# A change to a kernel

A Trainium2 kernel in raw Bass. Each change is traced through the code before it is run; then its result is given, and at the end why.

## The inputs

From the reference program:

~~~python
kernel_name = 'mk_cond_resid_d2_seqx_r2_fda650'
_drawn_inputs = setup_inputs
def setup_inputs(seed: int=0):
    np.random.seed(seed)
    _w = jnp.asarray
    def _rec_inputs():
        import jax
        import jax.numpy as jnp
        _rk = jax.random.key(seed)
        x = -0.000125 + 0.9999 * jax.random.normal(jax.random.fold_in(_rk, 1), (32, 512, 512), jnp.float32)
        _lenS = 512 - jax.random.randint(jax.random.fold_in(_rk, 7), (32,), 0, max(1, 512 // 4) + 1, jnp.int32)
        _lenS2 = 512 - jax.random.randint(jax.random.fold_in(_rk, 8), (32,), 0, max(1, 512 // 4) + 1, jnp.int32)
        cond_1024 = 0.00513981 + 1.0024 * jax.random.normal(jax.random.fold_in(_rk, 11), (32, 512), jnp.float32)
        return (x, cond_1024)
    x, cond_1024 = _rec_inputs()
    def _L0_cond_setup():
        import jax, jax.numpy as jnp
        import numpy as np
        IN_FEATURES = 512
        OUT_FEATURES = 512
        BATCH = 32
        SEQ = 512
        EPS = 1e-08
        key = jax.random.key(seed)
        k1, k2, k3 = jax.random.split(key, 3)
        Efou = jax.random.normal(k1, (BATCH, SEQ, IN_FEATURES), dtype=jnp.float32)
        y = jax.random.normal(k2, (BATCH, IN_FEATURES), dtype=jnp.float32)
        weight = jax.random.normal(k3, (IN_FEATURES, OUT_FEATURES), dtype=jnp.float32)
        return {'Efou': Efou, 'y': y, 'weight': weight}
    _L0_cond_all = _L0_cond_setup()
    _L0_cond_in = {k: v for k, v in _L0_cond_all.items() if k in ('weight',)}
    del _L0_cond_all
    def _L1_cond_setup():
        import jax, jax.numpy as jnp
        import numpy as np
        N, T, D, H = (64, 256, 512, 512)
        key = jax.random.key(seed)
        k1, k2, k3, k4 = jax.random.split(key, 4)
        x = jax.random.normal(k1, (N, T, D), dtype=jnp.float32)
        h0 = jax.random.normal(k2, (N, H), dtype=jnp.float32)
        Wx = jax.random.normal(k3, (D, H), dtype=jnp.float32) / jnp.sqrt(jnp.float32(D))
        Wh = jax.random.normal(k4, (H, H), dtype=jnp.float32) / jnp.sqrt(jnp.float32(H))
        b = jnp.zeros((H,), dtype=jnp.float32)
        return {'x': x, 'h0': h0, 'Wx': Wx, 'Wh': Wh, 'b': b}
    _L1_cond_all = _L1_cond_setup()
    _L1_cond_in = {k: v for k, v in _L1_cond_all.items() if k in ('Wx', 'Wh', 'b')}
    del _L1_cond_all
    return {'x': x, 'cond_1024': cond_1024, 'L0_cond_weight': _L0_cond_in['weight'], 'L1_cond_Wx': _L1_cond_in['Wx'], 'L1_cond_Wh': _L1_cond_in['Wh'], 'L1_cond_b': _L1_cond_in['b']}
def setup_inputs(seed=0):
    import zlib
    import numpy as np
    out = dict(_drawn_inputs(seed))
    spreads = {'L1_cond_b': (0.0, 0.1)}
    factors = {}
    for name, (base, spread) in spreads.items():
        noise = np.random.default_rng([zlib.crc32(name.encode()), seed]).standard_normal(out[name].shape)
        drawn = base * np.exp(spread * noise) if base else spread * noise
        out[name] = jnp.asarray(drawn.astype(out[name].dtype))
    for name, factor in factors.items():
        out[name] = (out[name] * factor).astype(out[name].dtype)
    return out
~~~

## The kernel

This version passes the check below.

~~~python
from contextlib import ExitStack
import concourse.bass as bass
from concourse import mybir
F32 = mybir.dt.float32
F32R = mybir.dt.float32r
ALU = mybir.AluOpType
ACT = mybir.ActivationFunctionType
G = 32
NJ = 4
NC = 4
STEPS = 16
QT = 4
NQ = STEPS // QT
DMA = 16
EPS = 1e-8
def build(nc, x, cond, w0, wx, wh, bias, out):
    B, SEQ, D = x.shape
    assert B == G and D == NJ * 128 and SEQ % (2 * STEPS) == 0
    NB = SEQ // STEPS
    COLS = STEPS * B
    SCALE = 1.0 / float(D) ** 0.5
    x_rows = x.rearrange("b t (j c) -> j b t c", j=NJ)
    out_rows = out.rearrange("b t (j c) -> j b t c", j=NJ)
    cond_rows = cond.rearrange("b (j c) -> j b c", j=NJ)
    def weight_rows(w):
        return w.rearrange("(j k p) n -> j p k n", j=NJ, k=NC)
    with ExitStack() as ctx:
        def sb(name, shape, dt=F32):
            return ctx.enter_context(nc.sbuf_tensor(name, shape, dt))
        def bank(name):
            return ctx.enter_context(nc.psum_tensor(name, [128, 512], F32))
        def sem(name):
            return ctx.enter_context(nc.semaphore(name))
        w0_sb = sb("w0_sb", [128, NC, D])
        w0_sq = sb("w0_sq", [128, NC, D])
        wx_sb = sb("wx_sb", [128, NC, D])
        wh_sb = sb("wh_sb", [128, NC, D])
        cond_r = sb("cond_r", [128, 128])
        ys = sb("ys", [128, NC, B])
        ys2 = sb("ys2", [128, NC, B])
        dem = sb("dem", [128, NC, B])
        dem_s = sb("dem_s", [128, 128])
        dem_0 = sb("dem_0", [128, 128])
        dem_q = sb("dem_q", [128, 128])
        table_probe = sb("table_probe", [128, 2])
        bias_r = sb("bias_r", [128, 128])
        bias_t = sb("bias_t", [128, NC, G])
        x_in = sb("x_in", [128, 2, STEPS, 128])
        x_t = sb("x_t", [128, 2, NC, STEPS, B])
        xs = sb("xs", [128, NC, STEPS, B])
        yd = sb("yd", [128, 2, STEPS, B])
        x1_t = sb("x1_t", [128, 2, NC, STEPS, B])
        xwb_t = sb("xwb_t", [128, 2, COLS])
        xwb = sb("xwb", [128, 2, STEPS, 128])
        h_r = sb("h_r", [128, 2, 128])
        h_t = sb("h_t", [128, STEPS, NC, B])
        o_t = sb("o_t", [128, 2, QT * 128])
        o_r = sb("o_r", [128, NQ, QT, 128])
        z = [bank(f"z{i}") for i in range(2)]
        y_ps = [bank(f"y_ps{i}") for i in range(2)]
        xw_ps = [bank(f"xw_ps{i}") for i in range(4)]
        cond_in = sem("cond_in")
        bias_in = sem("bias_in")
        w0_in = sem("w0_in")
        wx_in = sem("wx_in")
        wh_in = sem("wh_in")
        bias_clear = sem("bias_clear")
        probe_clear = sem("probe_clear")
        probe_rooted = sem("probe_rooted")
        cond_turned = sem("cond_turned")
        ys_done = sem("ys_done")
        dem_step = sem("dem_step")
        w0_squared = sem("w0_squared")
        dem_summed = sem("dem_summed")
        dem_root = sem("dem_root")
        bias_done = sem("bias_done")
        x_loaded = [sem(f"x_loaded{i}") for i in range(2)]
        x_turned = sem("x_turned")
        xs_scaled = sem("xs_scaled")
        y_done = sem("y_done")
        yd_done = sem("yd_done")
        x1_done = sem("x1_done")
        xw_done = sem("xw_done")
        xwb_done = sem("xwb_done")
        xwb_turned = sem("xwb_turned")
        z_product = sem("z_product")
        z_summed = sem("z_summed")
        h_done = sem("h_done")
        h_turned = sem("h_turned")
        o_summed = sem("o_summed")
        o_turned = sem("o_turned")
        o_stored = [sem(f"o_stored{q}") for q in range(NQ)]
        def blk(n, k=0):
            return (n[0], n[1] + k)
        def par(n):
            return n[1] % 2
        def upto(rate, n, c):
            return 2 * rate * n[0] + (rate * n[1] + c)
        def pairs(n):
            return n[0] + n[1] // 2
        def exists(n):
            return not isinstance(n[0], int) or 0 <= 2 * n[0] + n[1] < NB
        def is_block_0(n):
            return isinstance(n[0], int) and 2 * n[0] + n[1] == 0
        def y_bank(m, c):
            return xw_ps[c] if is_block_0(m) and c >= 2 else y_ps[c % 2]
        def is_early(m, what):
            if what is scale_x:
                return is_block_0(m) or is_block_0(blk(m, -1))
            return what is sum_x1 and is_block_0(m)
        def wait(eng, semaphore, count):
            if not isinstance(count, int) or count > 0:
                eng.wait_ge(semaphore, count)
        def schedule(window, first=-2):
            for n in range(first, NB):
                window((0, n))
        def scale_x(eng, m, c):
            if c == 0:
                eng.wait_ge(x_turned, upto(NQ, m, NQ))
                wait(eng, y_done, upto(NC, m, 0))
            eng.tensor_tensor(xs[:, c], x_t[:, par(m), c],
                              ys[:, c:c + 1, :].broadcast_to([128, STEPS, B]), ALU.mult).then_inc(xs_scaled, 1)
        def sum_x1(eng, m, c):
            eng.wait_ge(yd_done, upto(NC, m, c + 1))
            if c == 0:
                wait(eng, o_summed, upto(NQ, m, -NQ))
            eng.tensor_tensor(x1_t[:, par(m), c], yd[:, c % 2], x_t[:, par(m), c],
                              ALU.add).then_inc(x1_done, 1)
        block = ctx.enter_context(nc.Block())
        @block.sync
        def _(sp):
            def load(m):
                if not exists(m):
                    return
                wait(sp, x_turned, upto(NQ, m, -NQ))
                start = 2 * STEPS * m[0] + STEPS * m[1]
                for j in range(NJ):
                    sp.dma_start(x_in[G * j:G * j + G, par(m)],
                                 x_rows[j][:, bass.ds(start, STEPS), :]).then_inc(x_loaded[par(m)], DMA)
            def store(m, q):
                if not exists(m):
                    return
                wait(sp, o_turned, upto(NQ, m, q + 1))
                start = 2 * STEPS * m[0] + (STEPS * m[1] + QT * q)
                for j in range(NJ):
                    sp.dma_start(out_rows[j][:, bass.ds(start, QT), :],
                                 o_r[G * j:G * j + G, q]).then_inc(o_stored[q], DMA)
            load((0, 0))
            for j in range(NJ):
                sp.dma_start(cond_r[G * j:G * j + G, :], cond_rows[j]).then_inc(cond_in, DMA)
            sp.wait_ge(x_loaded[0], NJ * DMA)
            for j in range(NJ):
                sp.dma_start(wx_sb[G * j:G * j + G], weight_rows(wx)[j]).then_inc(wx_in, DMA)
            sp.wait_ge(bias_clear, 1)
            sp.dma_start(bias_r[0:128:G, :], bias.rearrange("(j c) -> j c", j=NJ)).then_inc(bias_in, DMA)
            def window(n):
                load(blk(n, 3))
                if is_block_0(blk(n, 2)):
                    for j in range(NJ):
                        sp.dma_start(wh_sb[G * j:G * j + G], weight_rows(wh)[j]).then_inc(wh_in, DMA)
                store(blk(n, -1), NQ - 1)
                for q in range(NQ - 1):
                    store(n, q)
            schedule(window)
            store((0, NB - 1), NQ - 1)
            for q in range(NQ):
                sp.wait_ge(o_stored[q], NJ * DMA * NB)
        @block.scalar
        def _(act):
            act.wait_ge(probe_clear, 1)
            nc.scalar.activation(table_probe[:, 0:1], table_probe[:, 0:1], ACT.Sqrt).then_inc(probe_rooted, 1)
            for j in range(NJ):
                act.dma_start(w0_sb[G * j:G * j + G], weight_rows(w0)[j]).then_inc(w0_in, DMA)
            def tanh(n, t):
                act.wait_ge(z_summed, upto(STEPS, n, t + 1))
                nc.scalar.activation(h_r[:, t % 2], z[t % 2][:, 0:128], ACT.Tanh).then_inc(h_done, 1)
            def add_bias(m, c):
                act.wait_ge(xw_done, upto(NC, m, c + 1))
                wait(act, xwb_turned, upto(NC, m, c - 1))
                nc.scalar.activation(xwb_t[:, c % 2], xw_ps[c][:, :], ACT.Identity,
                                     bias=bias_t[:, c, 0:1]).then_inc(xwb_done, 1)
            def window(n):
                next_ = blk(n, 1)
                fills = {10: [(add_bias, next_, 0)], 11: [(add_bias, next_, 1)],
                         12: [(add_bias, next_, 2)], 14: [(add_bias, next_, 3)]}
                for t in range(STEPS):
                    if exists(n):
                        tanh(n, t)
                    for what, m, c in fills.get(t, []):
                        if exists(m):
                            what(m, c)
            act.wait_ge(w0_in, NJ * DMA)
            for k in range(NC):
                nc.scalar.activation(w0_sq[:, k], w0_sb[:, k], ACT.Square).then_inc(w0_squared, 1)
            act.wait_ge(dem_step, 1)
            nc.scalar.activation(dem_0[:, :], dem_s[:, :], ACT.Sqrt).then_inc(dem_root, 1)
            act.wait_ge(probe_rooted, 1)
            nc.scalar.activation(table_probe[:, 1:2], table_probe[:, 0:1], ACT.Tanh)
            act.wait_ge(bias_done, 1)
            schedule(window, first=-1)
        @block.gpsimd
        def _(pool):
            def sum_out(pool, m, q):
                pool.wait_ge(h_turned, upto(STEPS, m, QT * q + QT + 1))
                wait(pool, o_turned, upto(NQ, m, q - 1))
                nc.gpsimd.tensor_tensor(
                    o_t[:, q % 2].rearrange("p (t c b) -> p c t b", t=QT, c=NC),
                    h_t[:, QT * q:QT * q + QT].rearrange("p t c b -> p c t b"),
                    x1_t[:, par(m), :, QT * q:QT * q + QT, :], ALU.add).then_inc(o_summed, 1)
            def window(n):
                ahead, next_, last = blk(n, 2), blk(n, 1), blk(n, -1)
                order = [(sum_out, last, 3), (sum_x1, next_, 0), (sum_x1, next_, 1),
                         (sum_out, n, 0), (sum_x1, next_, 2), (sum_x1, next_, 3),
                         (scale_x, ahead, 0), (scale_x, ahead, 1), (sum_out, n, 1),
                         (scale_x, ahead, 2), (scale_x, ahead, 3), (sum_out, n, 2)]
                for what, m, c in order:
                    if exists(m) and not is_early(m, what):
                        what(pool, m, c)
            pool.wait_ge(ys_done, 1)
            schedule(window, first=-1)
            sum_out(pool, (0, NB - 1), NQ - 1)
        @block.vector
        def _(dve):
            def turn_x(m, q):
                if q == 0:
                    dve.wait_ge(x_loaded[par(m)], (pairs(m) + 1) * (NJ * DMA))
                    wait(dve, x1_done, upto(NC, m, -NC))
                nc.vector.transpose(
                    x_t[:, par(m), :, QT * q:QT * q + QT, :].rearrange("p c t b -> p t c b"),
                    x_in[:, par(m), QT * q:QT * q + QT, :]).then_inc(x_turned, 1)
            def scale_y(m, c):
                dve.wait_ge(y_done, upto(NC, m, c + 1))
                bank = y_bank(m, c)
                wait(dve, x1_done, upto(NC, m, c - 1))
                nc.vector.tensor_tensor(yd[:, c % 2], bank[:, :].rearrange("p (t b) -> p t b", b=B),
                                        dem[:, c:c + 1, :].broadcast_to([128, STEPS, B]), ALU.mult).then_inc(yd_done, 1)
            def turn_xwb(m, c):
                dve.wait_ge(xwb_done, upto(NC, m, c + 1))
                nc.vector.transpose(xwb[:, par(m), :, G * c:G * c + G],
                                    xwb_t[:, c % 2].rearrange("p (t b) -> p t b", b=B)).then_inc(xwb_turned, 1)
            def turn_out(m, q):
                dve.wait_ge(o_summed, upto(NQ, m, q + 1))
                wait(dve, o_stored[q], upto(NJ * DMA, m, 0))
                nc.vector.transpose(o_r[:, q].rearrange("p t c -> p (t c)"),
                                    o_t[:, q % 2]).then_inc(o_turned, 1)
            def chain(n, t):
                dve.wait_ge(z_product, upto(STEPS, n, t + 1))
                if t == 0:
                    dve.wait_ge(xwb_turned, upto(NC, n, NC))
                nc.vector.tensor_tensor(z[t % 2][:, 0:128], z[t % 2][:, 0:128], xwb[:, par(n), t],
                                        ALU.add).then_inc(z_summed, 1)
                dve.wait_ge(h_done, upto(STEPS, n, t + 1))
                if t % QT == 0:
                    wait(dve, o_summed, upto(NQ, n, t // QT + 1 - NQ))
                nc.vector.transpose(h_t[:, t].rearrange("p c b -> p (c b)"), h_r[:, t % 2]).then_inc(h_turned, 1)
            def window(n):
                ahead, next_, last = blk(n, 2), blk(n, 1), blk(n, -1)
                fills = {0: (scale_y, next_, 0), 2: (scale_y, next_, 1), 4: (scale_y, next_, 2),
                         6: (scale_y, next_, 3), 1: (turn_x, ahead, 0), 3: (turn_x, ahead, 1),
                         5: (turn_x, ahead, 2), 7: (turn_x, ahead, 3), 10: (turn_xwb, next_, 0),
                         11: (turn_xwb, next_, 1), 13: (turn_xwb, next_, 2), 15: (turn_xwb, next_, 3),
                         8: (turn_out, last, 3), 9: (turn_out, n, 0), 12: (turn_out, n, 1),
                         14: (turn_out, n, 2)}
                for t in range(STEPS):
                    if exists(n):
                        chain(n, t)
                    what, m, c = fills[t]
                    if exists(m):
                        what(m, c)
            nc.vector.memset(bias_r[:, :], 0.0).then_inc(bias_clear, 1)
            nc.vector.memset(table_probe[:, :], 0.0).then_inc(probe_clear, 1)
            dve.wait_ge(cond_in, NJ * DMA)
            h_start = h_t[:, STEPS - 1].rearrange("p c b -> p (c b)")
            nc.vector.transpose(h_start, cond_r[:, :]).then_inc(h_turned, 1)
            dve.wait_ge(h_turned, 1)
            ys_flat = ys[:, :, :].rearrange("p c b -> p (c b)")
            nc.vector.tensor_scalar(ys_flat, h_start, SCALE, None, ALU.mult).then_inc(ys_done, 1)
            dve.wait_ge(ys_done, 1)
            nc.vector.tensor_tensor(ys2[:, :, :], ys[:, :, :], ys[:, :, :], ALU.mult).then_inc(ys_done, 1)
            first, second = (0, 0), (0, 1)
            for q in range(NQ):
                turn_x(first, q)
            for c in range(NC):
                scale_x(dve, first, c)
            dve.wait_ge(bias_in, DMA)
            nc.vector.transpose(bias_t[:, :, :].rearrange("p c b -> p (c b)"), bias_r[:, :]).then_inc(bias_done, 1)
            dve.wait_ge(dem_summed, 1)
            nc.vector.tensor_scalar(dem_s[:, :], xw_ps[0][:, 0:128], EPS, None, ALU.add).then_inc(dem_step, 1)
            dve.wait_ge(dem_root, 1)
            nc.vector.reciprocal(dem_0[:, :], dem_0[:, :]).then_inc(dem_step, 1)
            dve.wait_ge(dem_step, 2)
            nc.vector.tensor_tensor(dem_q[:, :], dem_0[:, :], dem_0[:, :], ALU.mult).then_inc(dem_step, 1)
            dve.wait_ge(dem_step, 3)
            nc.vector.tensor_tensor(dem_q[:, :], dem_q[:, :], dem_s[:, :], ALU.mult).then_inc(dem_step, 1)
            dve.wait_ge(dem_step, 4)
            nc.vector.tensor_scalar(dem_q[:, :], dem_q[:, :], -0.5, 1.5, ALU.mult, ALU.add).then_inc(dem_step, 1)
            dve.wait_ge(dem_step, 5)
            nc.vector.tensor_tensor(dem_q[:, :], dem_0[:, :], dem_q[:, :], ALU.mult).then_inc(dem_step, 1)
            dve.wait_ge(dem_step, 6)
            nc.vector.transpose(dem[:, :, :].rearrange("p c b -> p (c b)"), dem_q[:, :]).then_inc(dem_step, 1)
            dve.wait_ge(dem_step, 7)
            scale_y(first, 0)
            sum_x1(dve, first, 0)
            turn_x(second, 0)
            for c in range(1, NC):
                scale_y(first, c)
                sum_x1(dve, first, c)
                turn_x(second, c)
            for c in range(NC):
                scale_x(dve, second, c)
                turn_xwb(first, c)
            schedule(window, first=0)
            turn_out((0, NB - 1), NQ - 1)
        @block.tensor
        def _(pe):
            def product(ps, w, a, c, k):
                for j in range(NJ):
                    mm = nc.tensor.matmul(ps[G * j:G * j + G, :], w[:, k, 128 * j + G * c:128 * j + G * c + G], a,
                                          start=(k == 0), stop=(k == NC - 1))
                return mm
            def y_chunk(m, c):
                if y_bank(m, c) is y_ps[c % 2]:
                    wait(pe, yd_done, upto(NC, m, c - 1))
                for k in range(NC):
                    if c == 0:
                        pe.wait_ge(xs_scaled, upto(NC, m, k + 1))
                    mm = product(y_bank(m, c), w0_sb, xs[:, k].rearrange("p t b -> p (t b)"), c, k)
                    if k == NC - 1:
                        mm.then_inc(y_done, 1)
                    yield
            def xw_chunks(m, parts):
                for c, k in parts:
                    if c == 0:
                        pe.wait_ge(x1_done, upto(NC, m, k + 1))
                        if is_block_0(m) and k == 0:
                            pe.wait_ge(wx_in, NJ * DMA)
                    if k == 0:
                        wait(pe, xwb_done, upto(NC, m, c - 3))
                        if is_block_0(m) and c >= 2:
                            pe.wait_ge(yd_done, c + 1)
                    mm = product(xw_ps[c], wx_sb, x1_t[:, par(m), k].rearrange("p t b -> p (t b)"), c, k)
                    if k == NC - 1:
                        mm.then_inc(xw_done, 1)
                    yield
            def chain(n, t):
                pe.wait_ge(h_turned, upto(STEPS, n, t + 1))
                if is_block_0(n) and t == 0:
                    pe.wait_ge(wh_in, NJ * DMA)
                for k in range(NC):
                    for j in range(NJ):
                        mm = nc.tensor.matmul(z[t % 2][G * j:G * j + G, 0:128], h_t[:, (t - 1) % STEPS, k],
                                              wh_sb[:, k, 128 * j:128 * j + 128], start=(k == 0), stop=(k == NC - 1))
                mm.then_inc(z_product, 1)
            XW_PARTS = [(0, 0), (0, 1), (1, 0), (1, 1), (0, 2), (1, 2), (0, 3), (1, 3)] + \
                       [(c, k) for c in (2, 3) for k in range(NC)]
            PER_STEP = 2 * NC * NC // STEPS
            WARM = 1
            def keep_warm(count):
                for _ in range(count):
                    for j in range(NJ):
                        nc.tensor.matmul(y_ps[0][G * j:G * j + G, :], w0_sb[:, 0, G * j:G * j + G],
                                         xs[:, 0].rearrange("p t b -> p (t b)"), start=True, stop=True)
            def fill(n):
                ahead, next_ = blk(n, 2), blk(n, 1)
                if exists(next_):
                    for c in range(1, NC):
                        yield from y_chunk(next_, c)
                    yield from xw_chunks(next_, XW_PARTS)
                if exists(ahead):
                    yield from y_chunk(ahead, 0)
            def window(n):
                products = fill(n)
                for t in range(STEPS):
                    if exists(n):
                        chain(n, t)
                    filled = 0
                    while filled < PER_STEP and next(products, True) is None:
                        filled += 1
                    if filled < WARM and exists(n) and t < STEPS - 1:
                        keep_warm(WARM - filled)
                for _ in products:
                    pass
            pe.wait_ge(ys_done, 2)
            pe.wait_ge(w0_in, NJ * DMA)
            pe.wait_ge(w0_squared, NC)
            for k in range(NC):
                for j in range(NJ):
                    mm = nc.tensor.matmul(xw_ps[0][G * j:G * j + G, 0:128], ys2[:, k],
                                          w0_sq[:, k, 128 * j:128 * j + 128], start=(k == 0), stop=(k == NC - 1))
            mm.then_inc(dem_summed, 1)
            for _ in y_chunk((0, 0), 0):
                pass
            schedule(window, first=-1)
_INS = ['x', 'cond_1024', 'L0_cond_weight', 'L1_cond_Wx', 'L1_cond_Wh', 'L1_cond_b']
_OUTS = [((32, 512, 512), 'float32')]
def kernel(**inputs):
    import numpy as _np
    import concourse.bacc as _bacc
    from concourse import mybir as _mybir
    from concourse.bass_utils import run_bass_kernel_spmd as _run
    nc = _bacc.Bacc("TRN2", target_bir_lowering=False, num_devices=1)
    arrays, args = {}, []
    for name in _INS:
        a = _np.ascontiguousarray(inputs[name])
        arrays[f"in_{name}_dram"] = a
        args.append(nc.dram_tensor(f"in_{name}_dram", a.shape, _mybir.dt.from_np(a.dtype), kind="ExternalInput").ap())
    for i, (shape, dtype) in enumerate(_OUTS):
        dt = _mybir.dt.from_np(_np.dtype(dtype))
        args.append(nc.dram_tensor(f"out_{i}_dram", shape, dt, kind="ExternalOutput").ap())
    build(nc, *args)
    r = _run(nc, [arrays], core_ids=[0])
    return r.results[0]["out_0_dram"]
~~~

## The check

Each version is built for the chip and then run in the instruction-level simulator with its race detector on. The run must end, and the outputs must be finite and agree with the reference within bounds. A version can fail by a data race, a semaphore race, a deadlock, NaN or inf, wrong values, a read of memory that it has not written, or a refusal by the build. The simulator fills memory that was never written with NaN and refuses most reads of bytes that still belong to an earlier tile.

## Change 1, to the kernel above

~~~diff
--- before.py
+++ after.py
@@ -11,6 +11,9 @@
 STEPS = 16
 QT = 4
 NQ = STEPS // QT
+HALVES = 2
+HC = NC // HALVES
+HW = HC * G
 DMA = 16
 EPS = 1e-8
 def build(nc, x, cond, w0, wx, wh, bias, out):
@@ -52,6 +55,7 @@
         x1_t = sb("x1_t", [128, 2, NC, STEPS, B])
         xwb_t = sb("xwb_t", [128, 2, COLS])
         xwb = sb("xwb", [128, 2, STEPS, 128])
+        z_s = sb("z_s", [128, 2, 128])
         h_r = sb("h_r", [128, 2, 128])
         h_t = sb("h_t", [128, STEPS, NC, B])
         o_t = sb("o_t", [128, 2, QT * 128])
@@ -172,8 +176,11 @@
             for j in range(NJ):
                 act.dma_start(w0_sb[G * j:G * j + G], weight_rows(w0)[j]).then_inc(w0_in, DMA)
             def tanh(n, t):
-                act.wait_ge(z_summed, upto(STEPS, n, t + 1))
-                nc.scalar.activation(h_r[:, t % 2], z[t % 2][:, 0:128], ACT.Tanh).then_inc(h_done, 1)
+                for half in range(HALVES):
+                    at = HW * half
+                    act.wait_ge(z_summed, HALVES * upto(STEPS, n, t) + half + 1)
+                    nc.scalar.activation(h_r[:, t % 2, at:at + HW], z_s[:, t % 2, at:at + HW],
+                                         ACT.Tanh).then_inc(h_done, 1)
             def add_bias(m, c):
                 act.wait_ge(xw_done, upto(NC, m, c + 1))
                 wait(act, xwb_turned, upto(NC, m, c - 1))
@@ -201,7 +208,7 @@
         @block.gpsimd
         def _(pool):
             def sum_out(pool, m, q):
-                pool.wait_ge(h_turned, upto(STEPS, m, QT * q + QT + 1))
+                pool.wait_ge(h_turned, HALVES * upto(STEPS, m, QT * q + QT + 1))
                 wait(pool, o_turned, upto(NQ, m, q - 1))
                 nc.gpsimd.tensor_tensor(
                     o_t[:, q % 2].rearrange("p (t c b) -> p c t b", t=QT, c=NC),
@@ -247,12 +254,17 @@
                 dve.wait_ge(z_product, upto(STEPS, n, t + 1))
                 if t == 0:
                     dve.wait_ge(xwb_turned, upto(NC, n, NC))
-                nc.vector.tensor_tensor(z[t % 2][:, 0:128], z[t % 2][:, 0:128], xwb[:, par(n), t],
-                                        ALU.add).then_inc(z_summed, 1)
-                dve.wait_ge(h_done, upto(STEPS, n, t + 1))
-                if t % QT == 0:
-                    wait(dve, o_summed, upto(NQ, n, t // QT + 1 - NQ))
-                nc.vector.transpose(h_t[:, t].rearrange("p c b -> p (c b)"), h_r[:, t % 2]).then_inc(h_turned, 1)
+                for half in range(HALVES):
+                    at = HW * half
+                    nc.vector.tensor_tensor(z_s[:, t % 2, at:at + HW], z[t % 2][:, at:at + HW],
+                                            xwb[:, par(n), t, at:at + HW], ALU.add).then_inc(z_summed, 1)
+                for half in range(HALVES):
+                    at = HW * half
+                    dve.wait_ge(h_done, HALVES * upto(STEPS, n, t) + half + 1)
+                    if t % QT == 0 and half == 0:
+                        wait(dve, o_summed, upto(NQ, n, t // QT + 1 - NQ))
+                    nc.vector.transpose(h_t[:, t, HC * half:HC * half + HC].rearrange("p c b -> p (c b)"),
+                                        h_r[:, t % 2, at:at + HW]).then_inc(h_turned, 1)
             def window(n):
                 ahead, next_, last = blk(n, 2), blk(n, 1), blk(n, -1)
                 fills = {0: (scale_y, next_, 0), 2: (scale_y, next_, 1), 4: (scale_y, next_, 2),
@@ -271,8 +283,8 @@
             nc.vector.memset(table_probe[:, :], 0.0).then_inc(probe_clear, 1)
             dve.wait_ge(cond_in, NJ * DMA)
             h_start = h_t[:, STEPS - 1].rearrange("p c b -> p (c b)")
-            nc.vector.transpose(h_start, cond_r[:, :]).then_inc(h_turned, 1)
-            dve.wait_ge(h_turned, 1)
+            nc.vector.transpose(h_start, cond_r[:, :]).then_inc(h_turned, HALVES)
+            dve.wait_ge(h_turned, HALVES)
             ys_flat = ys[:, :, :].rearrange("p c b -> p (c b)")
             nc.vector.tensor_scalar(ys_flat, h_start, SCALE, None, ALU.mult).then_inc(ys_done, 1)
             dve.wait_ge(ys_done, 1)
@@ -343,10 +355,11 @@
                         mm.then_inc(xw_done, 1)
                     yield
             def chain(n, t):
-                pe.wait_ge(h_turned, upto(STEPS, n, t + 1))
                 if is_block_0(n) and t == 0:
                     pe.wait_ge(wh_in, NJ * DMA)
                 for k in range(NC):
+                    if k % HC == 0:
+                        pe.wait_ge(h_turned, HALVES * upto(STEPS, n, t) + k // HC + 1)
                     for j in range(NJ):
                         mm = nc.tensor.matmul(z[t % 2][G * j:G * j + G, 0:128], h_t[:, (t - 1) % STEPS, k],
                                               wh_sb[:, k, 128 * j:128 * j + 128], start=(k == 0), stop=(k == NC - 1))
~~~

### Trace

1. The diff, hunk by hunk.
   - Constants: HALVES=2, HC=2, HW=64.
   - New SBUF `z_s` [128,2,128] F32.
   - ACT `tanh`: two 64-column activations from `z_s` instead of PSUM `z`, with `z_summed` waits and `h_done` increments per half.
   - Pool `sum_out`: the `h_turned` threshold is doubled.
   - DVE `chain`: two adds `z` + `xwb` -> `z_s`, then two transposes of `h_r` into `h_t[:, t, 2*half:2*half+2]`.
   - DVE start: the first transpose increments `h_turned` by 2, and the wait is for 2.
   - PE `chain`: the `h_turned` wait moves inside the k loop, at k=0 and k=2.

2. Space and names. `z_s` adds 1024 bytes per partition. The largest tensors are four tensors of 16384 bytes (`x_in`, `x_t`, `x1_t`, `xwb`) and then those of 8192 bytes, the four weight tensors among them, so growth is small against roughly 208 KiB. `HW`, `HC` and `HALVES` are shadowed nowhere in `build`.

3. `h_turned` counts. Let s = 16·block + t. The initial transpose gives 2, and each step gives 2 more. After half 0 of step s-1 the value is 2+2(s-1)+1 = 2s+1, and after half 1 it is 2s+2.
   - PE waits `HALVES * upto(STEPS, n, t) + k // HC + 1`: 2s+1 at k=0 and 2s+2 at k=2.
   - At s=0 the waits are 1 and 2, both met by the single increment of 2.
   - At s=1 they are 3 and 4; at s=200, 401 and 402; at s=511, 1023 and 1024.
   - The final value is 2+1024=1026. The last `sum_out` (m=31, q=3) waits 2·(496+17)=1026, so it is reached exactly.
   - For m=0, q=0 Pool waits 2·5=10 = 2+2·4, that is, steps 0..3 both halves.

4. `z_summed` and `h_done`. Each gains 2 per step. ACT waits 2s+1 and then 2s+2; DVE waits `HALVES * upto(STEPS, n, t) + half + 1` on `h_done`, the same numbers. At s=0: 1, 2. At s=511: 1023, 1024. These two semaphores have no other waiter in the code, and each is incremented by one engine only, whose queue is strict FIFO. No mixed-source count arises.

5. Is the increment of 2 on a compute instruction legal? `nc.vector.transpose(h_start, cond_r[:, :]).then_inc(h_turned, HALVES)`. The Trainium skill's front page gives "compute semaphores by 1", beside the 16 for DMA. That phrase gives the usual step; no printed assert shows a refusal of a larger immediate. This remains a residual risk rather than a demonstrated fault. The count is otherwise consistent: the following `dve.wait_ge(h_turned, HALVES)` passes only once that instruction has completed, and so orders the read of `h_start` by the `ys` scale.

6. Does half a transpose give the same data? DVE transposes separate 32×32 blocks. `h_r` column 32c+f on partition 32j+b goes to partition 32j+f, column 32c+b. Half 0 covers c=0,1 with input columns 0:64 and output `h_t[:, t, 0:2]`; half 1 covers c=2,3 with 64:128 and 2:4. Both are [128,64] with contiguous "(c b)". PE's k reads `h_t[:, (t-1)%16, k]`: k=0,1 need only half 0, k=2,3 need half 1. The k=0 wait covers the first pair and the k=2 wait the second.

7. Can PE overwrite `z[t % 2]` too early, given its wait is now weaker? At step s, k=0 with `start=True` writes the bank that the adds of s-2 read. Wait 2s+1 needs transpose half 0 of s-1, which waited `h_done` ≥ 2(s-1)+1, which needed `z_summed` ≥ 2(s-1)+1. That value includes both increments of s-2. Both reads of the bank have completed.

8. Is there a bank collision with the adds of s-1? Those read the other `z` bank, so no shared bank results even if half 1 still ran. Both adds also precede the transposes in DVE's order. ACT no longer touches `z`, so the PSUM pairing ACT/PE on it disappears. The DVE write into PSUM is gone too.

9. `z_s` reuse. The adds of step s write `z_s[:, t%2]`, last read by ACT at s-2. DVE waited `h_done` for both halves of s-2 before that step's transposes, so the reads ended. First read: at s=0, ACT half 0 reads columns 0:64 after `z_summed`≥1, which the add into `z_s[:, 0, 0:64]` raised; half 1 reads 64:128 after 2. No unwritten byte is read.

10. `h_r` reuse. ACT writes `h_r[:, t%2, 0:64]` at s after `z_summed` ≥ 2s+1. That add waited `z_product` ≥ s+1, whose matmul group includes the k=2 wait on `h_turned` ≥ 2s+2, meaning both transposes of s-1 and therefore of s-2 are complete. The explicit chain stays intact because the second PE wait covers half 1.

11. `h_t` reuse. The `o_summed` wait sits at `t % QT == 0 and half == 0`. Half 1 follows it on the same queue, and so do steps t+1..t+3, so Pool's read of the old quarter has ended. PE's old read of slot t was sixteen steps back, covered by later `z_product` waits. For slot 15 at t=15, PE's step 0 read of the initial state is equally behind. New overlap: PE reads `h_t[:, t-1, 0:2]` while DVE writes `[..., 2:4]`, which are disjoint bytes.

12. PE accumulation across the new wait. The group in `z[t%2]` has k=0 first on all four 32-partition column groups, then k=1, the wait, k=2, k=3. No other PE instruction is emitted between, and each j group is its own quadrant, so the `start` bits survive. `mm.then_inc(z_product, 1)` remains on the last matmul.

13. Other orders leaning on the old wait. `keep_warm` writes `y_ps[0]`. Windows with both neighbours have 12+16+4=32 parts, two per step, so it never fires there. In window 30 there are 28 parts, so it fires at t=14; the last `scale_y` from `y_ps[0]` is in DVE fill t=4, long before the transpose half 0 of step 13 that PE awaited. In window 31 no `scale_y` remains. `xs` has no later writer. The wait for `wh_in` now precedes the `h_turned` wait, and its DMA is issued in `sync` window (0,-2), without dependence on the chain.

14. Cycle search. Step s: PE group -> DVE add0, add1 -> ACT tanh0 -> DVE transpose0 -> PE k=0,1 of s+1; ACT tanh1 -> DVE transpose1 -> PE k=2,3. ACT tanh1 needs only add1, issued before DVE's first `h_done` wait. Fills keep their positions after both halves. No cycle closes.

15. Operands. Each add has one PSUM input and one SBUF input, an SBUF output and partition start 0, so neither the second-PSUM-input nor the quadrant warning applies. `xwb[:, par, t, at:at+64]` was filled by `turn_xwb`, awaited at t==0 through `xwb_turned`, before both halves. Arithmetic stays fp32.

16. Weighing. No fault was found. The riskiest new access is PE's k=0 write to `z[t % 2]` with only half of the previous state turned; it closes through `act.wait_ge(z_summed, ...)` of step s-1 as in step 7, and h_r reuse closes through the k=2 wait. The increment of 2 is the only open doubt. The forecast is a pass.

Verdict before the run: it passes the check (chance of passing: 91 in 100).

### Result

The version passed the check. It also gave the right result on a Trainium2 chip.

## Why change 1 passed

A near version failed with a data race:

~~~text
PsumBankConflict: PSUM bank conflict (core 0): Activation READ(z0) and the earlier DVE WRITE(z0) both use PSUM bank 0, partitions 0-31, and nothing orders them: the earlier instruction is DVE instruction #43 and engine Activation is only synchronized with DVE instructions through #42.
Prior Instruction I-4237 : DVE TensorTensor out=[dt.float32@z0_set+64:[[512, 128], [1, 64]]] in=[dt.float32@z0_set+64:[[512, 128], [1, 64]], dt.float32@xwb_set+64:[[4096, 128], [1, 64]]] op=AluOpType.add  update:S[z_summed]++1
[cut]
~~~

From that version to this one:

~~~diff
--- before.py
+++ after.py
@@ -56,4 +56,5 @@
         xwb_t = sb("xwb_t", [128, 2, COLS])
         xwb = sb("xwb", [128, 2, STEPS, 128])
+        z_s = sb("z_s", [128, 2, 128])
         h_r = sb("h_r", [128, 2, 128])
         h_t = sb("h_t", [128, STEPS, NC, B])
@@ -179,5 +180,5 @@
                     at = HW * half
                     act.wait_ge(z_summed, HALVES * upto(STEPS, n, t) + half + 1)
-                    nc.scalar.activation(h_r[:, t % 2, at:at + HW], z[t % 2][:, at:at + HW],
+                    nc.scalar.activation(h_r[:, t % 2, at:at + HW], z_s[:, t % 2, at:at + HW],
                                          ACT.Tanh).then_inc(h_done, 1)
             def add_bias(m, c):
@@ -256,5 +257,5 @@
                 for half in range(HALVES):
                     at = HW * half
-                    nc.vector.tensor_tensor(z[t % 2][:, at:at + HW], z[t % 2][:, at:at + HW],
+                    nc.vector.tensor_tensor(z_s[:, t % 2, at:at + HW], z[t % 2][:, at:at + HW],
                                             xwb[:, par(n), t, at:at + HW], ALU.add).then_inc(z_summed, 1)
                 for half in range(HALVES):
~~~

The easiest place to break is ACT's first half of `tanh`, which runs while DVE's second add may still be in flight. ACT waits for `HALVES * upto(STEPS, n, t) + half + 1`, so at half 0 of step s it needs only 2s+1 increments. The add for columns 64:128 raises `z_summed` to 2s+2, and nothing orders that add before the first activation.

In the near version the add wrote back into `z[t % 2]` and ACT read its half from the same bank. The message shows this: ACT's READ(z0) is synchronized with DVE only through #42, while #43 is the add at `z0_set+64`. The columns differ, but both use bank 0. The rule that two engines must not access one bank and quadrant at once comes from the Trainium skill's PSUM page, and the message applies it as a bank conflict.

Here the add writes `z_s[:, t % 2, at:at + HW]` and ACT reads `z_s` at the same columns. ACT leaves the bank, and the unordered pair touches disjoint SBUF bytes. The add still reads PSUM `z`. PE returns to that bank two steps later, after a `h_turned` wait that both adds precede: the first transpose of s-1 needs ACT's wait for 2(s-1)+1, which counts both adds of s-2.

The trace in hindsight. The forecast was right, and steps 7 to 9 decided it. Step 8 holds the point the near version failed on, that ACT "no longer touches `z`", though step 16 ranks PE's early write as riskier and does not name the ACT/DVE pairing.

Step 11 is false where it says "PE's old read of slot t was sixteen steps back". Slot t is written at step s and read by PE at s+1, so the old read lies fifteen steps before the rewrite. Its conclusion survives, since `z_product` waits cover that distance.

The pass settles step 5's doubt: the build and simulator accept `.then_inc(h_turned, HALVES)` on a compute instruction, and the separate chip run gave the right result with it.

To carry over. When a per-step handoff between two engines is split into halves with one wait each, check whether the consumer's first half shares a PSUM bank with the producer's second half, since disjoint columns of one bank still conflict.
